# A change to a kernel

A Trainium2 kernel in raw Bass. Each change is traced through the code before it is run; then its result is given, and at the end why.

## The inputs

From the reference program:

~~~python
kernel_name = 'mk_pixart_resid_d1_seqx_r4_c5c29e'
~~~

The reference program's inputs, by name, type and shape:

~~~text
x: float32 [8, 256, 512]
ctx_2048: float32 [8, 256, 512]
itok_B_779_1933: int32 [8]
L0_ffn_gate_w: float32 [512, 8]
L0_ffn_w1: float32 [8, 512, 2048]
L0_ffn_b1: float32 [8, 2048]
L0_ffn_w2: float32 [8, 2048, 512]
L0_ffn_b2: float32 [8, 512]
L0_ffn_wd: float32 [8, 512, 32]
L0_ffn_wu: float32 [8, 32, 512]
L0_ffn_sw1: float32 [512, 2048]
L0_ffn_sb1: float32 [2048]
L0_ffn_sw2: float32 [2048, 512]
L0_ffn_sb2: float32 [512]
L0_ffn_swd: float32 [512, 32]
L0_ffn_swu: float32 [32, 512]
~~~

## The kernel

This version passes the check below. Parts that the changes do not touch are left out, as marked.

~~~python
from contextlib import ExitStack
import concourse.bass as bass
from concourse import mybir
import numpy as np
F32 = mybir.dt.float32
BF16 = mybir.dt.bfloat16
I32 = mybir.dt.int32
ALU = mybir.AluOpType
ACT = mybir.ActivationFunctionType
X_AXIS = mybir.AxisListType.X
P = 128
B, C, L = 8, 256, 512
T, D = B * C, L
HEADS, HD = 8, 32
GROUPS = T // P
GH = P // HD
QT = L // P
SCALE = 1.0 / (64 ** 0.5 * float(np.log(20)))
EPS = 1e-5
E, TOPK, RANK = 8, 2, 32
F = 4 * D
CAP = int(T * 1.25 / E)
SLOTS = TOPK * CAP
CH = SLOTS // P
KB, FB = D // P, F // P
PASS = 256
GPP = PASS // P
DROPPED = 1 << 14
WIDE = RANK * 3
class Signal:
    def __init__(self, sem, step):
        self.sem, self.step, self.value = sem, step, 0
    def now(self):
        return self, self.value
class Queue:
    def __init__(self):
        self.items, self.passed = [], {}
    def wait(self, *marks):
        for signal, value in marks:
            if self.passed.get(signal, 0) < value:
                self.passed[signal] = value
                self.items.append((None, signal.sem, value, None))
    def do(self, instruction, *args, done=None, **kwargs):
        self.items.append((instruction, args, kwargs, done))
        if done is not None:
            done.value += done.step
            return done.now()
    def issue(self, engine):
        for instruction, a, b, done in self.items:
# ... lines 50 to 55 left out
def build(nc, x, ctx_in, itok, gate_w, w1, b1, w2, b2, wd, wu, sw1, sb1, sw2, sb2, swd, swu, out):
    stack = ExitStack()
    with stack:
        def sb(name, shape, dt):
            return stack.enter_context(nc.sbuf_tensor(name, shape, dt))
        def signal(name, step=1):
            return Signal(stack.enter_context(nc.semaphore(name)), step)
        def dma_signal(name):
            return signal(name, 16)
        pe, act, dve, pool, sp = Queue(), Queue(), Queue(), Queue(), Queue()
        mm, tr = nc.tensor.matmul, nc.tensor.transpose
        dv, ac, gp = nc.vector, nc.scalar, nc.gpsimd
# ... lines 68 to 70 left out
        table = nc.dram_tensor("slot_table", [E * SLOTS, 2], I32, kind="Internal").ap()
# ... lines 72 to 75 left out
        wuf, wus = sb("wuf", [WIDE, D], F32), sb("wus", [P, D], BF16)
# ... lines 77 to 79 left out
        low = [sb(f"low{i}", [P, SLOTS], BF16) for i in range(2)]
        lowf = sb("lowf", [WIDE, SLOTS], F32)
        yout = [sb(f"yout{i}", [P, D], F32) for i in range(3)]
        ident = sb("ident", [P, P], F32)
        identb = sb("identb", [P, P], BF16)
        before = sb("before", [P, P], BF16)
        ones = sb("ones", [P, P], BF16)
        half = sb("half", [P, 1], F32)
        b1rows, b1cols = sb("b1rows", [P, P], F32), sb("b1cols", [P, E * FB], F32)
        sb1rows, sb1cols = sb("sb1rows", [FB, P], F32), sb("sb1cols", [P, FB], F32)
        b2f = sb("b2f", [E + 1, D], F32)
        b2parts = sb("b2parts", [E + 1, 3, D], BF16)
        gate = sb("gate", [P, KB, E], F32)
        logits = sb("logits", [P, GROUPS, E], F32)
        slots = sb("slots", [P, E, CH, 2], I32)
        base = nc.sbuf_base
        offset = [base + (-base) % 64]
        region_start = offset[0]
        limit = nc.sbuf_usable_end
        def at(name, shape, dt, size):
            n = size
            for s in shape[1:]:
                n *= s
            t = nc.alloc_sbuf_tensor_at(name, shape, dt, offset=offset[0])
            offset[0] += n + (-n) % 64
            if offset[0] > limit:
                raise ValueError(f"{name} ends at {offset[0]}, {limit} is the limit")
# ... lines 107 to 112 stand in the diff
        xn = at("xn", [P, L], F32, 4)
        routing_start = offset[0]
        QS = [at(f"QS{i}", [P, GH, L], BF16, 2) for i in range(NS)]
        KS = [at(f"KS{i}", [P, GH, L], BF16, 2) for i in range(NS)]
        VT = [at(f"VT{i}", [P, 2, QT, P], BF16, 2) for i in range(2)]
        prob = [at(f"prob{i}", [P, L], F32, 4) for i in range(3)]
        shh, shl = (hidden[:, k * FB * PASS:(k + 1) * FB * PASS].rearrange("p (f n) -> p f n", n=PASS) for k in range(2))
        NPH = 8
        spare = hidden[:, 2 * FB * PASS:2 * FB * PASS + 2 * NPH * L].rearrange("p (n l) -> p n l", l=L)
        ph = [spare[:, i, :] for i in range(NPH)]
        pl = [spare[:, NPH + i, :] for i in range(NPH)]
        split = [hidden[:, 2 * FB * PASS + (2 * NPH + 4 * i) * L:][:, 0:4 * L].rearrange("p (n l) -> p n l", l=L) for i in range(2)]
        rowmax = [at(f"rowmax{i}", [P, GH * QT], F32, 4) for i in range(2)]
        MS = at("MS", [P, GH * QT, HD], BF16, 2)
        rden = at("rden", [P, L], F32, 4)
        x2s = [at(f"x2_{i}", [P, L], F32, 4) for i in range(2)]
        x2r = [at(f"x2r{i}", [P, 2, L], BF16, 2) for i in range(2)]
        x2t = at("x2t", [P, KB, P], F32, 4)
        stat = at("stat", [P, 2, 6], F32, 4)
        mv = at("mv", [P, 2, 4], F32, 4)
# ... lines 133 to 144 stand in the diff
        s_const = signal("s_const")
# ... lines 146 to 163 stand in the diff
        pool.wait(s_pool.now())
        pool.do(gp.tensor_copy, identb[:, :], ident[:, :], done=s_const)
        fill(before[:, :], 0.0)
        pool.do(gp.affine_select, out=before[:, :], in_=before[:, :], compare_op=ALU.is_ge, fill=1.0,
                base=0, pattern=[[-1, P]], channel_multiplier=1, done=s_const)
        pool.wait(s_const.now())
# ... lines 170 to 191 stand in the diff
            return mark
        def chain():
            last = []
            def link(*args, done=s_dve, **kwargs):
                dve.wait(*last)
# ... lines 197 to 215 stand in the diff
        s_split = signal("s_split")
        s_khi = signal("s_khi")
        s_stack = [dma_signal(f"s_stack{i}") for i in range(NS)]
        s_vt, s_vtc = signal("s_vt"), signal("s_vtc")
        s_phv = signal("s_phv")
        s_S, s_max = signal("s_S"), signal("s_max")
        s_ms, s_mrow, s_mrowc = signal("s_ms"), signal("s_mrow"), signal("s_mrowc")
        s_ST, s_exp, s_ph, s_pl, s_pv = (signal(n) for n in ("s_ST", "s_exp", "s_ph", "s_pl", "s_pv"))
        s_out = signal("s_out")
        s_x1st = [dma_signal(f"s_x1st{i}") for i in range(GROUPS)]
        s_x2, s_x2r = signal("s_x2hi"), signal("s_x2lo")
        s_x2st = [dma_signal(f"s_x2st{i}") for i in range(2)]
        s_x2t, s_x2tc = signal("s_x2t"), signal("s_x2tc")
        s_gate, s_logit, s_xt = signal("s_gate"), signal("s_logit"), signal("s_xt")
# ... lines 230 to 236 stand in the diff
            link(dv.bn_aggr, mv[:, k, 0:2], stat[:, k, :])
            yield
            m = link(dv.tensor_scalar, mv[:, k, 2:3], mv[:, k, 1:2], EPS, None, ALU.add)
            pool.wait(m)
            m = pool.do(gp.tensor_tensor, mv[:, k, 3:4], mv[:, k, 2:3], half[:, :], ALU.pow, done=s_rstd)
            yield
            yield
            dve.wait(m)
            link(dv.tensor_scalar, dst, src, mv[:, k, 0:1], mv[:, k, 3:4], ALU.subtract, ALU.mult)
            yield
        def load_group(g):
            rows = slice(P * g, P * g + P)
            if g >= NX:
                sp.wait(x2_done[g - NX], x1_stored[g - NX])
            x_loaded[g] = sp.do(nc.sync.dma_start, xin[g % NX][:, :], x_rows[rows, :], done=s_x[g % NX])
            if g >= 2:
                sp.wait(split_done[g - 2], khi_done[g - 2])
            c_loaded[g] = sp.do(nc.sync.dma_start, cin[g % 2][:, :], ctx_rows[rows, :], done=s_c[g % 2])
        def prepare(g):
# ... lines 256 to 276 left out
            if g >= NS:
                sp.wait(st_done[g - NS])
            sp.wait(split_done[g], khi_done[g])
# ... lines 280 to 286 left out
        def transpose_values(g, b):
            pe.wait(split_done[g], khi_done[g], bank_free[b])
# ... lines 289 to 302 left out
        def score_max(g, i, b):
            h, t = divmod(i, QT)
            s = g % NS
            pe.wait(stacked[g], bank_free[b])
# ... lines 307 to 309 left out
        def max_rows(g, b):
# ... lines 311 to 317 left out
            pe.wait(m, bank_free[b])
# ... lines 319 to 332 left out
        def exponentials(g, i, b):
# ... lines 334 to 336 left out
            pe.wait(stacked[g], mrowc_done[g], bank_free[b])
# ... lines 338 to 357 left out
        def weighted_values(g, t, b_out, b_sum):
# ... lines 359 to 361 left out
            if t == 0:
                pe.wait(bank_free[b_out], bank_free[b_sum])
# ... lines 364 to 377 left out
        def finish_attention(g, b_out, b_sum):
# ... lines 379 to 392 left out
            sp.wait(out_done[g])
# ... lines 394 to 406 left out
            sp.wait(m)
# ... lines 408 to 410 left out
        def transpose_tokens(g, b):
            p, col = g // GPP, (g % GPP) * P
            x2 = x2s[g % 2]
            pe.wait(x2_done[g], bank_free[b])
# ... lines 415 to 420 left out
            m = act.do(ac.activation, x2t[:, :, :].rearrange("p k t -> p (k t)"), bank(b), ACT.Copy, done=s_x2tc)
            pe.wait(m)
            for k in range(KB):
                pe.do(mm, bank(b)[:, 0:E], x2t[:, k, :], gate[:, k, :], start=k == 0, stop=k == KB - 1,
                      done=s_gate if k == KB - 1 else None)
            gate_done[g] = s_gate.now()
            hi, lo = xth[p % 2][:, :, col:col + P], xtl[p % 2][:, :, col:col + P]
            dve.wait(m)
            if p >= 2:
                dve.wait(pass_up_done[p - 2])
            step(dv.tensor_copy, hi, x2t[:, :, :])
            xt_ready[g] = dve.do(dv.tensor_tensor, lo, x2t[:, :, :], hi, ALU.subtract, done=s_xt)
            dve.wait(gate_done[g])
            bank_free[b] = dve.do(dv.tensor_copy, logits[:, g, :], bank(b)[:, 0:E], done=s_logit)
        gate_done, pass_up_done = {}, {}
        s_up, s_gelu, s_hh, s_hl = signal("s_up"), signal("s_gelu"), signal("s_hh"), signal("s_hl")
# ... lines 437 to 442 stand in the diff
        last_down = [constants]
        w1_ready, w2_ready, wd_ready, wu_ready = {}, {}, {}, {}
        def rank_features(x_hi, x_lo, halves, units):
            n = count["rank"]
            count["rank"] += 1
            b0 = units[count["up"] % len(units)]
            count["up"] += 1
            pe.wait(wd_ready["now"], *[bank_free[b0 + j] for j in range(len(halves))])
            for j, (c0, w) in enumerate(halves):
                k = 0
                for weights, data in ((wdh, x_hi), (wdh, x_lo), (wdl, x_hi)):
                    for kb in range(KB):
                        k += 1
                        pe.do(mm, bank(b0 + j)[0:WIDE, 0:w], weights[:, kb, :], data[:, kb, c0:c0 + w],
                              start=k == 1, stop=k == 3 * KB, done=s_up if (j, k) == (len(halves) - 1, 3 * KB) else None)
            act.wait(s_up.now())
            w, total = halves[0][1], sum(w for _, w in halves)
# ... lines 460 to 472 left out
        def up_block(x_hi, x_lo, halves, fb, units, bias, hh, hl, shared=False):
            n = count["up"]
            count["up"] += 1
            b0 = units[n % len(units)]
            pe.wait(w1_ready["now"][fb // 4], *[bank_free[b0 + j] for j in range(len(halves))])
            f0 = fb * P
            k = 0
            for weights, data in ((w1h, x_hi), (w1h, x_lo), (w1l, x_hi)):
                for kb in range(KB):
                    k += 1
                    for j, (c0, w) in enumerate(halves):
                        pe.do(mm, bank(b0 + j)[:, 0:w], weights[:, kb, f0:f0 + P], data[:, kb, c0:c0 + w],
                              start=k == 1, stop=k == 3 * KB, done=s_up if (j, k) == (len(halves) - 1, 3 * KB) else None)
            act.wait(s_up.now())
            w, total = halves[0][1], sum(w for _, w in halves)
            ring = 4 if total <= SLOTS // 2 else 2
            if n - ring in h_split:
                act.wait(h_split[n - ring])
            h_out = hf[n % 2][:, (n % ring) // 2 * total:][:, 0:total]
            m = act.do(ac.activation, h_out.rearrange("p (j w) -> p j w", w=w),
                       PB[:, b0:b0 + len(halves), 0:w], ACT.Gelu, bias=bias, done=s_gelu)
            for j in range(len(halves)):
                bank_free[b0 + j] = m
            if shared:
                act.wait(m, last_down[0])
                m = act.do(ac.activation, hh[:, fb, 0:total], h_out, ACT.Copy, done=s_hha)
                pool.wait(m, last_down[0])
                h_split[n] = pool.do(gp.tensor_tensor, hl[:, fb, 0:total], h_out, hh[:, fb, 0:total],
                                     ALU.subtract, done=s_hlp)
            else:
                dve.wait(m, last_down[0])
                dve.wait(dve.do(dv.tensor_copy, hh[:, fb, 0:total], h_out, done=s_hh))
                h_split[n] = dve.do(dv.tensor_tensor, hl[:, fb, 0:total], h_out, hh[:, fb, 0:total],
                                    ALU.subtract, done=s_hl)
            return n
        def down_chunk(c, first_up, rank_n, ybanks, store, hh, hl):
# ... lines 509 to 512 left out
            pe.wait(bank_free[b], low_done[rank_n], wu_ready["now"])
            pe.do(mm, bank(b), low[rank_n % 2][:, cols], wus[:, :], start=True, stop=False)
            for fb in range(FB):
                pe.wait(h_split[first_up + fb], w2_ready["now"][fb // 4])
# ... lines 517 to 522 left out
            act.wait(down)
# ... lines 524 to 531 left out
        stage_free = {}
        def load_weights(stages, src, dst_hi, dst_lo, written_over):
# ... lines 534 to 536 left out
            sp.wait(*stage_free.get(i, []))
# ... lines 538 to 540 left out
            def split_them():
                act.wait(m, *written_over)
                hi = act.do(ac.activation, dst_hi, buf, ACT.Copy, done=s_whi)
                dve.wait(m, hi, *written_over)
                lo = dve.do(dv.tensor_tensor, dst_lo, buf, dst_hi, ALU.subtract, done=s_wlo)
                stage_free[i] = [hi, lo]
                return lo
            return split_them
        def w1_quarter(stages, w, q, written_over):
            cols = slice(q * 512, q * 512 + 512)
            return load_weights(stages, w.rearrange("(k p) f -> p k f", p=P)[:, :, cols], w1h[:, :, cols], w1l[:, :, cols], written_over)
        def w2_quarter(stages, w, q, written_over):
            rows = slice(q * 4, q * 4 + 4)
            return load_weights(stages, w.rearrange("(k p) d -> p k d", p=P)[:, rows, :], w2h[:, rows, :], w2l[:, rows, :], written_over)
        def rank_down_weights(w, written_over):
            sp.wait(written_over, *stage_free.get("wd", []))
            m = sp.do(nc.sync.dma_start, wdf[:, :, :], w.rearrange("(k p) r -> p k r", p=P), done=s_wd)
            dve.wait(m, written_over)
            for j in range(3):
                step(dv.tensor_copy, wdh[:, :, j * RANK:(j + 1) * RANK], wdf[:, :, :])
            for j in range(3):
                step(dv.tensor_tensor, wdl[:, :, j * RANK:(j + 1) * RANK], wdf[:, :, :], wdh[:, :, j * RANK:(j + 1) * RANK], ALU.subtract)
# ... lines 563 to 569 stand in the diff
            for j in range(3):
                sp.do(nc.sync.dma_start, wus[96 + j:97 + j, :], b2parts[bias_row:bias_row + 1, j, :], done=s_rankb)
            dve.wait(wu_loaded, written_over)
            step(dv.tensor_copy, wus[0:WIDE, :], wuf[:, :])
            m = step(dv.tensor_tensor, wus[64:96, :], wuf[64:96, :], wus[64:96, :], ALU.subtract)
            stage_free["wu"] = [m]
            dve.wait(s_rankb.now())
            wu_ready["now"] = m
            pe.wait(s_rankb.now())
        hstage = [hidden[:, k * FB * PASS:(k + 1) * FB * PASS].bitcast(F32) for k in range(2)]
        def shared_weights():
            w1_ready["now"], w2_ready["now"] = [], []
            quarters = [(w1_quarter, sw1, q, w1_ready) for q in range(4)] + [(w2_quarter, sw2, q, w2_ready) for q in range(4)]
            loads = [f(hstage, w, q, [constants]) for f, w, q, _ in quarters[:2]]
            yield
            for k, quarter in enumerate(quarters):
                quarter[3]["now"].append(loads[k]())
                if k + 2 < len(quarters):
                    f, w, q, _ = quarters[k + 2]
                    loads.append(f(hstage, w, q, [constants]))
                yield
            rank_down_weights(swd, constants)
            rank_up_weights(swu, E, constants)
            yield
        added = {}
        def store_shared(p, c):
            def store(n, b):
                y = yout[n % 3]
                m = act.do(ac.activation, y[:, :], bank(b), ACT.Copy, scale=0.2, done=s_y)
                rows = slice((p * GPP + c) * P, (p * GPP + c) * P + P)
                pool.wait(m, x1_stored[p * GPP + c])
                return m, pool.do(gp.dma_start, out[rows, :], y[:, :], accum_op=ALU.add, done=s_yst[n % 3])
# ... lines 602 to 608 stand in the diff
            r = rank_features(hi, lo, halves, FFN_BANKS)
# ... lines 610 to 616 stand in the diff
            first, r = pass_state[p]
            for c in range(GPP):
                yield from down_chunk(c, first, r, FFN_BANKS, store_shared(p, c), shh, shl)
            low_read[r] = last_down[0]
        def without_exponentials(w):
            side = finish_attention(2 * w - 1, *PV_BANKS[1]) if w >= 1 else iter(())
            for k, g in enumerate((2 * w, 2 * w + 1)):
                if g < GROUPS:
                    transpose_values(g, 3 if k else 6)
                for i in range(GH * QT):
                    if g < GROUPS:
                        score_max(g, i, i % 2)
                    next(side, None)
                    if k == 0 and i == 15:
                        for _ in side:
                            pass
                        for n in (2 * w + 2, 2 * w + 3):
                            if n < GROUPS:
                                load_group(n)
                    if (k, i) in ((0, 4), (1, 4)) and w >= 1:
                        transpose_tokens(g - 2, 2 if k else 7)
                    if i % 2:
                        yield
                if g < GROUPS:
                    max_rows(g, 3)
        def with_exponentials(w):
            for k, g in enumerate((2 * w, 2 * w + 1)):
                side = []
                if k == 1:
                    side.append(finish_attention(g - 1, *PV_BANKS[0]))
                if g + 2 < GROUPS:
                    side.append(prepare(g + 2))
                for i in range(GH * QT):
                    exponentials(g, i, i % 2)
                    if i % GH == GH - 1 and i >= 2 * GH - 1:
                        weighted_values(g, i // GH - 1, *PV_BANKS[k])
                    if i >= 1:
                        for _ in range(1 + k):
                            while side and next(side[0], "over") == "over":
                                side.pop(0)
                    if i % 4 == 3:
                        next(weights, None)
                    yield
                for rest in side:
# ... lines 661 to 694 stand in the diff
        onehotb = at("onehotb", [P, GROUPS, TOPK * E], BF16, 2)
        earlier = at("earlier", [P, GROUPS, TOPK * E], BF16, 2)
        chosen = at("chosen", [P, GROUPS, TOPK * E], F32, 4)
        rank_of_e = at("rank_of_e", [P, E], F32, 4)
        first_slot = at("first_slot", [P, E], F32, 4)
        red = at("red", [P, GROUPS], F32, 4)
        rsum = at("rsum", [P, GROUPS], F32, 4)
        weight = at("weight", [P, GROUPS, TOPK], F32, 4)
        place = at("place", [P, GROUPS, TOPK], F32, 4)
        place0 = at("place0", [P, GROUPS, TOPK], F32, 4)
        keep = at("keep", [P, GROUPS, TOPK], F32, 4)
        slot_of = at("slot_of", [P, GROUPS, TOPK], I32, 4)
        entry = at("entry", [P, GROUPS, TOPK, 2], I32, 4)
        empty = at("empty", [P, E * CH, 2], I32, 4)
        zrows = at("zrows", [P, 2 * D], BF16, 2)
        attention_over = [s_pv.now(), s_ST.now(), s_x2t.now(), s_logit.now(), s_xt.now(), s_out.now(),
                          s_x2r.now(), s_ph.now(), s_pl.now(), s_mrowc.now(), s_gate.now()]
        attention_over += [s.now() for s in s_x1st + s_x2st + s_stack]
        pool.wait(*attention_over)
        s_iota = signal("s_iota")
        s_fill = dma_signal("s_fill")
        pool.do(gp.iota, rank_of_e[:, :], pattern=[[-1, E]], base=E, channel_multiplier=0,
                allow_small_or_imprecise_dtypes=True, done=s_iota)
        pool.do(gp.iota, first_slot[:, :], pattern=[[SLOTS, E]], base=0, channel_multiplier=0,
                allow_small_or_imprecise_dtypes=True, done=s_iota)
        pool.do(gp.memset, empty[:, :, 1], 0, done=s_iota)
        pool.do(gp.iota, empty[:, :, 0], pattern=[[0, E * CH]], base=T, channel_multiplier=1, done=s_iota)
        for k in range(TOPK):
            pool.do(gp.iota, entry[:, :, k, 0], pattern=[[P, GROUPS]], base=0, channel_multiplier=1, done=s_iota)
        pool.do(gp.memset, zrows[:, :], 0.0, done=s_iota)
        iotas = s_iota.now()
        sp.wait(iotas)
        sp.do(nc.sync.dma_start, table.rearrange("(e p c) two -> p e (c two)", p=P, c=CH),
              empty[:, :, :].rearrange("p (e c) two -> p e (c two)", e=E), done=s_fill)
        sp.do(nc.sync.dma_start, xn_rows[T:T + P, :], zrows[:, :], done=s_fill)
        sp.do(nc.sync.dma_start, out[T:T + P, :], zrows[:, :].bitcast(F32), done=s_fill)
        filled = s_fill.now()
        def wide(ap):
# ... lines 733 to 799 stand in the diff
            if e:
                pool.wait(et_mark[e - 1])
            for c in range(CH):
                pool.do(gp.indirect_dma_start, out=xg[:, c, :], out_offset=None, in_=xn_rows,
                        in_offset=bass.IndirectOffsetOnAxis(ap=slots[:, e, c, 0:1], axis=0), bounds_check=T + P - 1,
                        oob_is_err=True, done=s_gather)
            gathered[e] = s_gather.now()
        gathered, et_mark = {}, {}
        def transpose_slots(e):
# ... lines 809 to 812 left out
            for c in range(CH):
                b = E_TR[c % 2]
                pe.wait(bank_free[b])
                view = bank(b).bitcast(BF16)
                for j in range(2 * KB):
                    pe.do(tr, view[:, j * P:j * P + P], xg[:, c, j * P:j * P + P], identb[:, :], done=s_et if j == 2 * KB - 1 else None)
# ... lines 819 to 822 left out
                mh = act.do(ac.activation, eth[e % 2][:, :, dst], src[:, 0], ACT.Copy, done=s_etc_h)
                act.wait(mh)
                ml = act.do(ac.activation, etl[e % 2][:, :, dst], src[:, 1], ACT.Copy, done=s_etc_l)
                bank_free[b] = ml
            et_mark[e] = s_et.now()
            expert_x[e] = [s_etc_h.now(), s_etc_l.now()]
        def store_expert(e, c):
            def store(n, b):
                y = yout[n % 3]
                act.wait(m_slots)
                m = act.do(ac.activation, y[:, :], bank(b), ACT.Copy, scale=slots[:, e, c, 1:2].bitcast(F32), done=s_y)
                pool.wait(m, filled, *[s.now() for s in s_yst])
                return m, pool.do(gp.indirect_dma_start, out=out, out_offset=bass.IndirectOffsetOnAxis(ap=slots[:, e, c, 0:1], axis=0),
# ... lines 836 to 843 stand in the diff
        pending = []
        def next_quarter(written_over):
            while len(pending) < len(order) and len(pending) <= quarter_at[0] + LEAD:
                _, f, w, q = order[len(pending)]
                pending.append(f(stages, w, q, []))
            quarter_at[0] += 1
            act.wait(written_over)
# ... lines 851 to 858 stand in the diff
            pe.wait(*expert_x[e])
            hi, lo = eth[e % 2], etl[e % 2]
            w2_free = last_down[0]
            r = rank_features(hi, lo, HALVES, E_UNITS)
            rank_up_weights(wu[e], e, w2_free)
            if e + 1 < E:
                gather(e + 1)
            first = count["up"]
            w2_ready["now"] = []
            for fb in range(FB):
                if fb % 4 == 0:
                    w2_ready["now"].append(next_quarter(w2_free))
                up_block(hi, lo, HALVES, fb, E_UNITS, b1cols[:, e * FB + fb:e * FB + fb + 1], hh, hl)
            et_read[e] = s_up.now()
            w1_free = s_up.now()
            w1_ready["next"] = []
            for c in range(CH):
# ... lines 876 to 884 left out
        sp.wait(*[s.now() for s in s_yst + s_x1st + s_x2st + [s_fill, s_scatter]])
        block = stack.enter_context(nc.Block())
        @block.sync
        def _(engine):
            sp.issue(engine)
        @block.gpsimd
        def _(engine):
            pool.issue(engine)
        @block.scalar
        def _(engine):
            act.issue(engine)
        @block.vector
        def _(engine):
            dve.issue(engine)
        @block.tensor
        def _(engine):
# ... lines 901 to 903 left out
def kernel(**inputs):
# ... lines 905 to 908 left out
    for name in _INPUTS:
        a = np.ascontiguousarray(inputs[name])
        arrays[f"in_{name}"] = a
        args.append(nc.dram_tensor(f"in_{name}", a.shape, mybir.dt.from_np(a.dtype), kind="ExternalInput").ap())
# ... lines 913 to 916 left out
~~~

## The check

Each version is built for the chip and then run in the instruction-level simulator with its race detector on. The run must end, and the outputs must be finite and agree with the reference within bounds. A version can fail by a data race, a semaphore race, a deadlock, NaN or inf, wrong values, a read of memory that it has not written, or a refusal by the build. The simulator fills memory that was never written with NaN and refuses most reads of bytes that still belong to an earlier tile.

## Change 1, to the kernel above

~~~diff
--- before.py
+++ after.py
@@ -107,6 +107,7 @@
             return t
         xth = [at(f"xth{i}", [P, KB, PASS], BF16, 2) for i in range(2)]
         xtl = [at(f"xtl{i}", [P, KB, PASS], BF16, 2) for i in range(2)]
+        gathered_start = offset[0]
         NX, NS = 4, 4
         xin = [at(f"xin{i}", [P, L], F32, 4) for i in range(NX)]
         cin = [at(f"cin{i}", [P, L], F32, 4) for i in range(2)]
@@ -133,12 +134,14 @@
         scale_i = at("scale_i", [P, B], I32, 4)
         scale_f = at("scale_f", [P, B], F32, 4)
         scales = at("scales", [P, B], F32, 4)
-        offset[0] = region_start
+        offset[0] = routing_start
         NST = 3
         stage = [at(f"stage{i}", [P, 2048], F32, 4) for i in range(NST)]
-        xg = at("xg", [P, CH, 2 * D], BF16, 2)
         eth = [at(f"eth{i}", [P, KB, SLOTS], BF16, 2) for i in range(2)]
         etl = [at(f"etl{i}", [P, KB, SLOTS], BF16, 2) for i in range(2)]
+        routing_scratch = offset[0]
+        offset[0] = gathered_start
+        xg = at("xg", [P, CH, 2 * D], BF16, 2)
         PB = stack.enter_context(nc.psum_tensor("banks", [P, 8, 512], F32))
         def bank(i):
             return PB[:, i, :]
@@ -146,18 +149,9 @@
         s_pool = signal("s_pool")
         s_dve = signal("s_dve")
         s_act = signal("s_act")
-        s_small = dma_signal("s_small")
         def fill(view, value):
             pool.do(gp.memset, view, value, done=s_pool)
             pool.wait(s_pool.now())
-        small = []
-        small.append(sp.do(nc.sync.dma_start, scale_i[:, :], itok.rearrange("(a b) -> a b", a=1).partition_broadcast(P).rearrange("p a b -> p (a b)"), done=s_small))
-        small.append(sp.do(nc.sync.dma_start, gate[:, :, :], gate_w.rearrange("(k p) e -> p k e", p=P), done=s_small))
-        small.append(sp.do(nc.sync.dma_start, b1rows[:, :], b1.rearrange("e (c p) -> (e c) p", p=P), done=s_small))
-        small.append(sp.do(nc.sync.dma_start, sb1rows[:, :], sb1.rearrange("(c p) -> c p", p=P), done=s_small))
-        small.append(sp.do(nc.sync.dma_start, b2f[0:E, :], b2, done=s_small))
-        small.append(sp.do(nc.sync.dma_start, b2f[E:E + 1, :], sb2.rearrange("(a d) -> a d", a=1), done=s_small))
-        loaded_small = small[-1]
         fill(ident[:, :], 0.0)
         pool.do(gp.affine_select, out=ident[:, :], in_=ident[:, :], compare_op=ALU.not_equal, fill=1.0,
                 base=0, pattern=[[-1, P]], channel_multiplier=1, done=s_pool)
@@ -170,22 +164,9 @@
         fill(ones[:, :], 1.0)
         fill(half[:, :], -0.5)
         fill(MS[:, :, :], 0.0)
-        fill(wus[96:P, :], 0.0)
-        for i in range(2):
-            fill(low[i][96:P, :], 1.0)
-        for i in range(NS):
-            fill(KS[i][96:P, :, :], 1.0)
         constants = s_pool.now()
         for queue in (dve, pe, act):
             queue.wait(s_const.now(), constants)
-        s_scale = signal("s_scale")
-        dve.wait(loaded_small)
-        m = dve.do(dv.tensor_copy, scale_f[:, :], scale_i[:, :], done=s_dve)
-        act.wait(m)
-        m = act.do(ac.activation, scales[:, :], scale_f[:, :], ACT.Ln, done=s_act)
-        dve.wait(m)
-        m_scale = dve.do(dv.tensor_scalar, scales[:, :], scales[:, :], SCALE, None, ALU.mult, done=s_scale)
-        act.wait(m_scale)
         def step(*args, **kwargs):
             mark = dve.do(*args, done=s_dve, **kwargs)
             dve.wait(mark)
@@ -197,19 +178,6 @@
                 last[:] = [dve.do(*args, done=done, **kwargs)]
                 return last[0]
             return link
-        step(dv.tensor_copy, b2parts[:, 0, :], b2f[:, :])
-        step(dv.tensor_tensor, b2f[:, :], b2f[:, :], b2parts[:, 0, :], ALU.subtract)
-        step(dv.tensor_copy, b2parts[:, 1, :], b2f[:, :])
-        m_b2 = step(dv.tensor_tensor, b2parts[:, 2, :], b2f[:, :], b2parts[:, 1, :], ALU.subtract)
-        s_bias = signal("s_bias")
-        s_biasc = signal("s_biasc")
-        pe.wait(loaded_small)
-        pe.do(tr, bank(3)[:, 0:P], b1rows[:, :], ident[:, :])
-        m = pe.do(tr, bank(3)[:, P:P + FB], sb1rows[:, :], ident[0:FB, 0:FB], done=s_bias)
-        dve.wait(m)
-        dve.do(dv.tensor_copy, b1cols[:, :], bank(3)[:, 0:P], done=s_biasc)
-        m_biascols = dve.do(dv.tensor_copy, sb1cols[:, :], bank(3)[:, P:P + FB], done=s_biasc)
-        act.wait(m_biascols)
         s_x = [dma_signal(f"s_x{i}") for i in range(NX)]
         s_c = [dma_signal(f"s_c{i}") for i in range(2)]
         s_rstd = signal("s_rstd")
@@ -230,7 +198,7 @@
         x_loaded, c_loaded, split_done, khi_done, stacked, vt_done = {}, {}, {}, {}, {}, {}
         s_released, st_done, mrow_done, out_done, x1_stored, x2_stored = {}, {}, {}, {}, {}, {}
         xt_ready = {}
-        bank_free = {i: m_biascols for i in range(8)}
+        bank_free = {i: constants for i in range(8)}
         def layer_norm(src, dst, k, link):
             link(dv.bn_stats, stat[:, k, :], src)
             yield
@@ -437,6 +405,7 @@
         s_hha, s_hlp = signal("s_hha"), signal("s_hlp")
         s_down, s_y = signal("s_down"), signal("s_y")
         s_yst = [dma_signal(f"s_yst{i}") for i in range(3)]
+        b2_parts_ready = []
         count = {"up": 0, "down": 0, "rank": 0}
         gelu_mark, h_split, low_done, y_stored = {}, {}, {}, {}
         low_read = {}
@@ -563,7 +532,7 @@
             stage_free["wd"] = [s_dve.now()]
             wd_ready["now"] = s_dve.now()
         def rank_up_weights(w, bias_row, written_over):
-            sp.wait(written_over, m_b2, *stage_free.get("wu", []))
+            sp.wait(written_over, *b2_parts_ready, *stage_free.get("wu", []))
             for j in range(3):
                 sp.do(nc.sync.dma_start, wuf[j * RANK:(j + 1) * RANK, :], w, done=s_wu)
             wu_loaded = s_wu.now()
@@ -602,7 +571,7 @@
             return store
         FFN_BANKS = [6, 7]
         pass_state = {}
-        def shared_up(p):
+        def shared_up(p, helped=True):
             hi, lo = xth[p % 2], xtl[p % 2]
             pe.wait(*[xt_ready[p * GPP + i] for i in range(GPP)])
             halves = [(0, PASS)]
@@ -610,7 +579,7 @@
             pass_state[p] = (count["up"], r)
             yield
             for fb in range(FB):
-                up_block(hi, lo, halves, fb, FFN_BANKS, sb1cols[:, fb:fb + 1], shh, shl, shared=True)
+                up_block(hi, lo, halves, fb, FFN_BANKS, sb1cols[:, fb:fb + 1], shh, shl, shared=helped)
                 yield
             pass_up_done[p] = s_up.now()
         def shared_down(p):
@@ -661,34 +630,76 @@
                     for _ in rest:
                         pass
                 weighted_values(g, QT - 1, *PV_BANKS[k])
-        def together(main, other, ratio):
+        def together(main, other, ratio, all_of_other=True):
             owed = 0.0
             for _ in main:
                 owed += ratio
                 while owed >= 1:
                     owed -= 1
                     next(other, None)
-            for _ in other:
-                pass
+            if all_of_other:
+                for _ in other:
+                    pass
         PV_BANKS = [(4, 5), (2, 3)]
         weights = shared_weights()
         load_group(0)
         load_group(1)
+        s_small = dma_signal("s_small")
+        sp.do(nc.sync.dma_start, scale_i[:, :], itok.rearrange("(a b) -> a b", a=1).partition_broadcast(P).rearrange("p a b -> p (a b)"), done=s_small)
+        sp.do(nc.sync.dma_start, gate[:, :, :], gate_w.rearrange("(k p) e -> p k e", p=P), done=s_small)
+        sp.do(nc.sync.dma_start, b1rows[:, :], b1.rearrange("e (c p) -> (e c) p", p=P), done=s_small)
+        sp.do(nc.sync.dma_start, sb1rows[:, :], sb1.rearrange("(c p) -> c p", p=P), done=s_small)
+        sp.do(nc.sync.dma_start, b2f[0:E, :], b2, done=s_small)
+        sp.do(nc.sync.dma_start, b2f[E:E + 1, :], sb2.rearrange("(a d) -> a d", a=1), done=s_small)
+        loaded_small = s_small.now()
         for g in range(2):
             for _ in prepare(g):
                 pass
+        s_scale = signal("s_scale")
+        pool.wait(s_rstd.now())
+        for i in range(NS):
+            fill(KS[i][96:P, :, :], 1.0)
+        fill(wus[96:P, :], 0.0)
+        for i in range(2):
+            fill(low[i][96:P, :], 1.0)
+        filled_late = s_pool.now()
+        dve.wait(loaded_small)
+        m = dve.do(dv.tensor_copy, scale_f[:, :], scale_i[:, :], done=s_dve)
+        act.wait(m)
+        m = act.do(ac.activation, scales[:, :], scale_f[:, :], ACT.Ln, done=s_act)
+        dve.wait(m)
+        m_scale = dve.do(dv.tensor_scalar, scales[:, :], scales[:, :], SCALE, None, ALU.mult, done=s_scale)
+        act.wait(m_scale)
+        step(dv.tensor_copy, b2parts[:, 0, :], b2f[:, :])
+        step(dv.tensor_tensor, b2f[:, :], b2f[:, :], b2parts[:, 0, :], ALU.subtract)
+        step(dv.tensor_copy, b2parts[:, 1, :], b2f[:, :])
+        m_b2 = step(dv.tensor_tensor, b2parts[:, 2, :], b2f[:, :], b2parts[:, 1, :], ALU.subtract)
+        s_bias = signal("s_bias")
+        s_biasc = signal("s_biasc")
+        pe.wait(loaded_small, filled_late)
+        pe.do(tr, bank(5)[:, 0:P], b1rows[:, :], ident[:, :])
+        m = pe.do(tr, bank(5)[:, P:P + FB], sb1rows[:, :], ident[0:FB, 0:FB], done=s_bias)
+        dve.wait(m)
+        dve.do(dv.tensor_copy, b1cols[:, :], bank(5)[:, 0:P], done=s_biasc)
+        m_biascols = dve.do(dv.tensor_copy, sb1cols[:, :], bank(5)[:, P:P + FB], done=s_biasc)
+        act.wait(m_biascols)
+        dve.wait(filled_late)
+        sp.wait(filled_late)
+        bank_free[5] = m_biascols
+        b2_parts_ready[:] = [m_b2]
         next(weights)
         LAST = GROUPS // 2
-        for w in range(LAST + 2):
+        nothing = iter(())
+        for w in range(LAST):
             p = w - 2
-            up = shared_up(p) if p >= 0 else iter(())
-            down = shared_down(p) if p >= 0 else iter(())
             if p == 0:
                 for _ in weights:
                     pass
-            together(without_exponentials(w) if w <= LAST else iter(()), up, 17 / 16)
-            together(with_exponentials(w) if w < LAST else iter(()), down, 1)
-        offset[0] = routing_start
+            together(without_exponentials(w), shared_up(p) if p >= 0 else nothing, 17 / 16)
+            together(with_exponentials(w), shared_down(p) if p >= 0 else nothing, 1)
+        for _ in without_exponentials(LAST):
+            pass
+        offset[0] = routing_scratch
         probs = at("probs", [P, GROUPS, E], F32, 4)
         key = at("key", [P, GROUPS, E], F32, 4)
         onehot = at("onehot", [P, GROUPS, TOPK, E], F32, 4)
@@ -733,67 +744,89 @@
             return ap.unsqueeze(2).to_broadcast([P, GROUPS, E])
         def over_groups(ap):
             return ap.unsqueeze(1).to_broadcast([P, GROUPS, E])
-        dve.wait(iotas, s_logit.now(), *attention_over)
-        lg = logits[:, :, :]
-        step(dv.tensor_reduce, red[:, :], lg, X_AXIS, ALU.max)
-        m = step(dv.tensor_tensor, probs[:, :, :], lg, wide(red[:, :]), ALU.subtract)
-        act.wait(m)
-        m = act.do(ac.activation, probs[:, :, :], probs[:, :, :], ACT.Exp, done=s_act)
-        dve.wait(m)
-        step(dv.tensor_reduce, rsum[:, :], probs[:, :, :], X_AXIS, ALU.add)
-        step(dv.reciprocal, rsum[:, :], rsum[:, :])
-        step(dv.tensor_tensor, probs[:, :, :], probs[:, :, :], wide(rsum[:, :]), ALU.mult)
-        for k in range(TOPK):
-            step(dv.tensor_reduce, weight[:, :, k], probs[:, :, :], X_AXIS, ALU.max)
-            step(dv.tensor_tensor, key[:, :, :], probs[:, :, :], wide(weight[:, :, k]), ALU.is_ge)
-            step(dv.tensor_tensor, key[:, :, :], key[:, :, :], over_groups(rank_of_e[:, :]), ALU.mult)
-            step(dv.tensor_reduce, red[:, :], key[:, :, :], X_AXIS, ALU.max)
-            step(dv.tensor_tensor, onehot[:, :, k, :], over_groups(rank_of_e[:, :]), wide(red[:, :]), ALU.is_equal)
-            if k == 0:
-                step(dv.scalar_tensor_tensor, probs[:, :, :], onehot[:, :, 0, :], -2.0, probs[:, :, :], ALU.mult, ALU.add)
-        step(dv.tensor_copy, onehotb[:, :, :], onehot[:, :, :, :].rearrange("p g k e -> p g (k e)"))
-        step(dv.memset, earlier[:, 0, :], 0.0)
-        for g in range(1, GROUPS):
-            step(dv.tensor_tensor, earlier[:, g, :], earlier[:, g - 1, :], onehotb[:, g - 1, :], ALU.add)
         s_place = signal("s_place")
-        pe.wait(s_dve.now(), bank_free[7])
-        n_all = GROUPS * TOPK * E
-        pe.do(mm, bank(7)[:, 0:n_all], before[:, :], onehotb[:, :, :].rearrange("p g k -> p (g k)"), start=True, stop=False)
-        m = pe.do(mm, bank(7)[:, 0:n_all], ones[:, :], earlier[:, :, :].rearrange("p g k -> p (g k)"), start=False, stop=True, done=s_place)
-        dve.wait(m)
-        oh = onehot[:, :, :, :].rearrange("p g k e -> p (g k e)")
-        ch = chosen[:, :, :].rearrange("p g k -> p (g k)")
-        gk = GROUPS * TOPK
-        step(dv.tensor_tensor, ch, bank(7)[:, 0:n_all], oh, ALU.mult)
-        bank_free[7] = s_dve.now()
-        step(dv.tensor_reduce, place[:, :, :].rearrange("p g k -> p (g k)"), ch.rearrange("p (a e) -> p a e", e=E), X_AXIS, ALU.add)
-        step(dv.tensor_tensor, ch.rearrange("p (a e) -> p a e", e=E), oh.rearrange("p (a e) -> p a e", e=E),
-             first_slot[:, :].unsqueeze(1).to_broadcast([P, gk, E]), ALU.mult)
-        step(dv.tensor_reduce, place0[:, :, :].rearrange("p g k -> p (g k)"), ch.rearrange("p (a e) -> p a e", e=E), X_AXIS, ALU.add)
-        step(dv.tensor_scalar, keep[:, :, :], place[:, :, :], float(CAP), float(DROPPED), ALU.is_ge, ALU.mult)
-        step(dv.tensor_tensor, place[:, :, :], place[:, :, :], place0[:, :, :], ALU.add)
-        step(dv.tensor_tensor, place[:, :, :], place[:, :, :], keep[:, :, :], ALU.add)
-        step(dv.tensor_copy, slot_of[:, :, 0], place[:, :, 0])
-        step(dv.tensor_scalar, slot_of[:, :, 1], place[:, :, 1], float(CAP), None, ALU.add)
-        m = step(dv.tensor_copy, entry[:, :, :, 1].bitcast(F32), weight[:, :, :])
+        entries_ready = []
+        def route():
+            dve.wait(iotas, s_logit.now(), *attention_over)
+            lg = logits[:, :, :]
+            step(dv.tensor_reduce, red[:, :], lg, X_AXIS, ALU.max)
+            yield
+            m = step(dv.tensor_tensor, probs[:, :, :], lg, wide(red[:, :]), ALU.subtract)
+            yield
+            act.wait(m)
+            m = act.do(ac.activation, probs[:, :, :], probs[:, :, :], ACT.Exp, done=s_act)
+            dve.wait(m)
+            step(dv.tensor_reduce, rsum[:, :], probs[:, :, :], X_AXIS, ALU.add)
+            yield
+            step(dv.reciprocal, rsum[:, :], rsum[:, :])
+            yield
+            step(dv.tensor_tensor, probs[:, :, :], probs[:, :, :], wide(rsum[:, :]), ALU.mult)
+            yield
+            for k in range(TOPK):
+                step(dv.tensor_reduce, weight[:, :, k], probs[:, :, :], X_AXIS, ALU.max)
+                yield
+                step(dv.tensor_tensor, key[:, :, :], probs[:, :, :], wide(weight[:, :, k]), ALU.is_ge)
+                yield
+                step(dv.tensor_tensor, key[:, :, :], key[:, :, :], over_groups(rank_of_e[:, :]), ALU.mult)
+                yield
+                step(dv.tensor_reduce, red[:, :], key[:, :, :], X_AXIS, ALU.max)
+                yield
+                step(dv.tensor_tensor, onehot[:, :, k, :], over_groups(rank_of_e[:, :]), wide(red[:, :]), ALU.is_equal)
+                yield
+                if k == 0:
+                    step(dv.scalar_tensor_tensor, probs[:, :, :], onehot[:, :, 0, :], -2.0, probs[:, :, :], ALU.mult, ALU.add)
+                    yield
+            step(dv.tensor_copy, onehotb[:, :, :], onehot[:, :, :, :].rearrange("p g k e -> p g (k e)"))
+            yield
+            step(dv.memset, earlier[:, 0, :], 0.0)
+            yield
+            for g in range(1, GROUPS):
+                step(dv.tensor_tensor, earlier[:, g, :], earlier[:, g - 1, :], onehotb[:, g - 1, :], ALU.add)
+                yield
+            pe.wait(s_dve.now(), bank_free[5])
+            n_all = GROUPS * TOPK * E
+            pe.do(mm, bank(5)[:, 0:n_all], before[:, :], onehotb[:, :, :].rearrange("p g k -> p (g k)"), start=True, stop=False)
+            m = pe.do(mm, bank(5)[:, 0:n_all], ones[:, :], earlier[:, :, :].rearrange("p g k -> p (g k)"), start=False, stop=True, done=s_place)
+            dve.wait(m)
+            oh = onehot[:, :, :, :].rearrange("p g k e -> p (g k e)")
+            ch = chosen[:, :, :].rearrange("p g k -> p (g k)")
+            gk = GROUPS * TOPK
+            step(dv.tensor_tensor, ch, bank(5)[:, 0:n_all], oh, ALU.mult)
+            yield
+            bank_free[5] = s_dve.now()
+            step(dv.tensor_reduce, place[:, :, :].rearrange("p g k -> p (g k)"), ch.rearrange("p (a e) -> p a e", e=E), X_AXIS, ALU.add)
+            yield
+            step(dv.tensor_tensor, ch.rearrange("p (a e) -> p a e", e=E), oh.rearrange("p (a e) -> p a e", e=E),
+                 first_slot[:, :].unsqueeze(1).to_broadcast([P, gk, E]), ALU.mult)
+            yield
+            step(dv.tensor_reduce, place0[:, :, :].rearrange("p g k -> p (g k)"), ch.rearrange("p (a e) -> p a e", e=E), X_AXIS, ALU.add)
+            yield
+            step(dv.tensor_scalar, keep[:, :, :], place[:, :, :], float(CAP), float(DROPPED), ALU.is_ge, ALU.mult)
+            yield
+            step(dv.tensor_tensor, place[:, :, :], place[:, :, :], place0[:, :, :], ALU.add)
+            yield
+            step(dv.tensor_tensor, place[:, :, :], place[:, :, :], keep[:, :, :], ALU.add)
+            yield
+            step(dv.tensor_copy, slot_of[:, :, 0], place[:, :, 0])
+            yield
+            step(dv.tensor_scalar, slot_of[:, :, 1], place[:, :, 1], float(CAP), None, ALU.add)
+            yield
+            m = step(dv.tensor_copy, entry[:, :, :, 1].bitcast(F32), weight[:, :, :])
+            yield
+            entries_ready.append(m)
         s_scatter = dma_signal("s_scatter")
-        pool.wait(m, iotas, filled)
-        for g in range(GROUPS):
-            for k in range(TOPK):
-                pool.do(gp.indirect_dma_start, out=table, out_offset=bass.IndirectOffsetOnAxis(ap=slot_of[:, g, k:k + 1], axis=0),
-                        in_=entry[:, g, k, :], in_offset=None, bounds_check=E * SLOTS - 1, oob_is_err=False, done=s_scatter)
-        s_table = dma_signal("s_table")
-        sp.wait(s_scatter.now())
-        m_slots = sp.do(nc.sync.dma_start, slots[:, :, :, :].rearrange("p e c two -> p e (c two)"),
-                        table.rearrange("(e p c) two -> p e (c two)", p=P, c=CH), done=s_table)
+        def scatter():
+            pool.wait(*entries_ready, iotas, filled)
+            for g in range(GROUPS):
+                for k in range(TOPK):
+                    pool.do(gp.indirect_dma_start, out=table, out_offset=bass.IndirectOffsetOnAxis(ap=slot_of[:, g, k:k + 1], axis=0),
+                            in_=entry[:, g, k, :], in_offset=None, bounds_check=E * SLOTS - 1, oob_is_err=False, done=s_scatter)
+                    yield
         s_gather = dma_signal("s_gather")
         s_et, s_etc_h, s_etc_l = signal("s_et"), signal("s_etc_h"), signal("s_etc_l")
         HALVES = [(0, CAP), (CAP, CAP)]
         E_UNITS, E_YBANKS, E_TR = [0, 2], [4, 5], [6, 7]
-        attention_over += [s_up.now(), m_slots, s_dve.now()]
         rows_stored = [s.now() for s in s_x2st]
-        for queue in (pe, act, dve, pool, sp):
-            queue.wait(*attention_over)
         expert_x, et_read = {}, {}
         def gather(e):
             pool.wait(m_slots, filled, *rows_stored)
@@ -836,8 +869,9 @@
                                   in_=y[:, :], in_offset=None, bounds_check=T + P - 1, oob_is_err=True, compute_op=ALU.add,
                                   done=s_yst[n % 3])
             return store
-        gather(0)
         stage_free.clear()
+        for queue in (pe, act, dve, pool, sp):
+            queue.wait(*attention_over)
         stages = [s[:, :] for s in stage]
         order = [(e, f, w[e], q) for e in range(E) for f, w in ((w1_quarter, w1), (w2_quarter, w2)) for q in range(4)]
         LEAD = NST - 1
@@ -851,8 +885,26 @@
             dve.wait(written_over)
             return pending[quarter_at[0] - 1]()
         quarter_at = [0]
-        w1_ready["next"] = [next_quarter(s_up.now()) for q in range(4)]
-        rank_down_weights(wd[0], s_up.now())
+        def first_weights():
+            w1_ready["next"] = []
+            for q in range(4):
+                for _ in range(6):
+                    yield
+                w1_ready["next"].append(next_quarter(s_up.now()))
+            rank_down_weights(wd[0], s_up.now())
+            yield
+        together(shared_up(6, False), route(), 4)
+        scattering = scatter()
+        together(shared_down(6), scattering, 0.5, all_of_other=False)
+        together(shared_up(7, False), scattering, 0.5, all_of_other=False)
+        for _ in scattering:
+            pass
+        s_table = dma_signal("s_table")
+        sp.wait(s_scatter.now())
+        m_slots = sp.do(nc.sync.dma_start, slots[:, :, :, :].rearrange("p e c two -> p e (c two)"),
+                        table.rearrange("(e p c) two -> p e (c two)", p=P, c=CH), done=s_table)
+        gather(0)
+        together(shared_down(7), first_weights(), 1)
         transpose_slots(0)
         for e in range(E):
             w1_ready["now"] = w1_ready["next"]
~~~

### Trace

1. Hunks in order.
 - 107: names `gathered_start` after `xtl`.
 - 133: `stage`, `eth` and `etl` move from `region_start` to `routing_start`; `routing_scratch` follows them; `xg` moves to `gathered_start`.
 - 146/170/197: small loads, scale, `b2parts`, bias columns and the fills of `wus`, `low` and `KS` leave the front.
 - 230: `bank_free` starts at `constants`.
 - 437/563: `b2_parts_ready` replaces `m_b2`.
 - 602/610: `shared_up` gains `helped`.
 - 661: the removed setup returns after `prepare(0)` and `prepare(1)`, using bank 5. The main loop ends at w=7, followed by `without_exponentials(8)`. Scratch starts at `routing_scratch`.
 - 733: routing becomes `route()` on bank 5; scatter becomes a generator; `attention_over` loses `s_up`, `m_slots` and `s_dve`.
 - 836/851: the queue waits come earlier; passes 6 and 7, routing, scatter and the first weights interleave.

2. Layout. CAP=320, SLOTS=640, CH=5. `xg` takes 5*1024*2 = 10240 bytes; `xin` plus `cin` are 8192+4096 = 12288, so `xg` ends in `cin[0]`, clear of `xth`/`xtl`. From `routing_start`, stages take 24576 and `eth`+`etl` 4*5120 = 20480, so `routing_scratch` is +45056. Attention there: `QS` 16384, `KS` 16384, `VT` 4096, `prob` 6144, `rowmax` 128, `MS` 1024, ending at +44160; then `rden` to +46208, `x2s` to +50304, `x2r` to +54400. Scratch needs 7616 bytes, ending at +52672 inside `x2r`. It meets neither the stages nor `scales`, and the region grows nowhere.

3. Setup moved past `prepare`. Who loses an early wait? PE reads `gate` and `b1rows` after `pe.wait(loaded_small, filled_late)`; `ident` is covered by the retained `s_const`/`constants` wait. ACT takes `sb1cols`/`b1cols` as bias after `act.wait(m_biascols)` and `scales` after `act.wait(m_scale)`. `s_small.now()` is 6*16 = 96, the full count. The bodies at 256-276 are left out, so whether `prepare` touches `scales` is unseen; the only printed wait on `m_scale` is ACT's, which does not suggest a DVE or Pool use.

4. Late fills. `fill(KS[i][96:P, :, :], 1.0)` now runs beside the stacking DMAs of groups 0 and 1. Could a DMA overwrite those rows? The earlier order filled first, and the ones had to survive stacking, so those DMAs leave rows 96-127 alone. PE's first score use follows `pe.wait(... filled_late)`. The bias rows `wus[96 + j:97 + j, :]` are DMA-written after `sp.wait(filled_late)`. The `low` ones are read by PE only, under the same wait.

5. Bank 5. Nothing uses it before the setup transposes, and `bank_free[5] = m_biascols` guards its next writer. Other banks start at `constants`, which is sound because nothing has touched them. For `route()`, the last user is the attention of group 14 on (4,5), finished in `with_exponentials(7)`, k=1. PE waits for `bank_free[5]`, DVE waits for `s_place` before reading, and the bank is handed back with `s_dve.now()`.

6. Main loop tail. At w=7 the loop runs pass 5. `without_exponentials(8)` finishes group 15 and transposes groups 14 and 15, pass 7, whose DVE writes wait for `pass_up_done[5]`, set at w=7. Bank 2 for group 15's tokens comes after `side` is drained at i=15. So `attention_over` is taken after the last attention instruction.

7. `attention_over` against the moved buffers.
 - Stages and `eth`: `QS`/`KS` reads end by `s_ST`, `VT` by `s_pv`, `prob` by `s_ph`/`s_pl`, `MS` and `rowmax` by `s_mrowc`.
 - `xg`: `cin` is read before `s_stack` (`sp.wait(split_done[g], khi_done[g])`); `xin` before `s_x2t` (PE waited `x2_done`) and `s_x1st`.
 - Scratch: `s_out`, `s_x2lo`, `s_x2t` and `s_x2st`.
 All five queues wait on this list before the expert phase; Pool waits before its first `iota`, and DVE at the start of `route()`.

8. The three dropped marks. `s_up` protected `xth`, which is no longer overlaid. `s_dve` protected the routing scratch, now disjoint. `m_slots` remains in `gather` and as `act.wait(m_slots)` in `store_expert`. `stage_free.clear()` forgets "wd" and "wu": `rank_down_weights(wd[0], s_up.now())` makes SP wait for PE work that itself waited for `wd_ready`; `rank_up_weights` waits for `w2_free`, behind PE's `wu_ready` wait. Both old reads are ordered transitively.

9. `helped=False`. `up_block` takes the DVE branch: `dve.wait(m, last_down[0])`, then `hh`, a wait, then `hl` and `h_split[n]` on `s_hl`. Pass 5's `hh` came from ACT and `hl` from Pool; PE waited on those before `last_down`, so the overwrites are ordered. The ring is 4 at total=256. After the rank feature takes number u, n=u+4 finds no entry for u and skips the wait; the slot's earlier reader is behind the previous down matmuls, which ACT already waited for (`act.wait(down)`). At the expert change to ring 2 the same wait protects both halves.

10. Interleaving. `shared_up(6)` yields 17 times, giving up to 68 route steps; `route()` has 5+11+1+1+15+10 = 43, and `together` drains it. `entries_ready` is filled before `scatter()` is first advanced, so its `pool.wait(*entries_ready, iotas, filled)` is not empty. All 32 scatters are drained before `sp.wait(s_scatter.now())`, the full count. Can waits form a cycle? Each new wait names a mark appended earlier in build order on every queue involved, so none points forward. `gather(0)` on Pool waits for `m_slots`, whose SP chain depends only on older work, the Pool scatter DMAs among it.

11. First weights. Each `next_quarter(s_up.now())` runs after all of pass 7's up matmuls are queued, so `w1h`/`w1l` are overwritten only after their last PE read. Call 0 loads quarters 0-2; call 1 loads quarter 3 into a stage whose `stage_free` call 0 set. `w2` is not touched, so pass 7's down product keeps its weights.

12. Weighing. No certain fault appears. The riskiest access is the early reuse of attention memory by `stage` and `xg` while shared pass 7 still runs. It is closed by `queue.wait(*attention_over)` on all five queues and by the disjoint placement of scratch and `xth`. The remaining doubt is the unseen body of `prepare` and its possible use of late constants. The forecast is a pass.

Verdict before the run: it passes the check (chance of passing: 83 in 100).

### Result

The version passed the check.

## Why change 1 passed

A near version failed with a data race:

~~~text
RaceCondition: Serialization hazard (Pool instruction with Q7 core 6 writing SBUF partitions 96-111 then Pool instruction with Q7 core 0 writing SBUF partitions 96-111): the earlier instruction is Pool instruction #15 and engine Pool is only synchronized with Pool instructions through #14 when the current instruction issues; two Q7 cores both reading, or both writing, the same 16 SBUF partitions at the same time can corrupt data and hang the Pool engine (seen on trn2 hardware). Make the Pool engine wait for the earlier instruction's completion before it issues the current one.
Earlier instruction:
[cut]
~~~

From that version to this one:

~~~diff
--- before.py
+++ after.py
@@ -657,4 +657,5 @@
                 pass
         s_scale = signal("s_scale")
+        pool.wait(s_rstd.now())
         for i in range(NS):
             fill(KS[i][96:P, :, :], 1.0)
~~~

The place most easily broken is the late setup on Pool. `layer_norm` puts a `gp.tensor_tensor` with `ALU.pow` on `mv`, from partition 0 over 128 partitions, so core 6 writes partitions 96-111. The moved `fill(KS[i][96:P, :, :], 1.0)` starts at partition 96, so core 0 writes the same partitions.

`fill` waits only after its own `memset`. After the pow, `dve.wait(m)` makes DVE wait, not Pool. The line that orders the pair is `pool.wait(s_rstd.now())`, placed after both `prepare` calls: it asks for the count of the last pow, and each later fill then waits on `s_pool`.

The near version lacks exactly this line and stops with core 6 of Pool instruction #15 against core 0 on partitions 96-111. The message as printed names no tensor, but the added wait is on `s_rstd`, which the printed code raises only at the pow, and adding it removes the fault.

The deciding rule is the message's: two cores must not both write the same 16 partitions at once. The Trainium skill's GPSIMD page supplies the ground: consecutive Pool instructions are no barrier between cores.

In the kernel before the change, the partition-96 fills followed `fill(MS[:, :, :], 0.0)`, whose own closing `pool.wait(s_pool.now())` protected the first of them.

The trace in hindsight. One statement is inexact: step 1 says that the removed setup returns after `prepare(0)` and `prepare(1)`, and step 3 repeats it as "Setup moved past `prepare`", but the six small loads return before both `prepare` calls, behind `load_group(1)`; the rest of the setup follows them, and no conclusion depended on this. No other step's conclusion is shown by the printed code to be false. The forecast rested on step 7's ordering of reused memory and step 4's ordering of the late fills against PE and the DMAs. Step 4 never looked at the Pool instruction in front of the first `KS` fill, and `pool.wait(s_rstd.now())` is quoted in no step, so the access that the near run shows breaking was not tested; step 12 named another as riskiest. Recounting gives the trace's figures: 7616 scratch bytes, an end at +52672, 43 route steps and 32 scatters. Step 3's doubt about `scales` and step 5's claim that nothing uses bank 5 earlier lean on left-out lines of `prepare`; the pass shows, for the simulator, that neither does harm. No chip run is shown.

To carry over. When Pool fills that start at a nonzero partition are moved behind other Pool work, check that Pool itself waits for the preceding instruction's completion, because cores are counted from the operand's start partition and another engine's wait does not hold Pool.
